# Two-layer model: wave-field mixing, routed-head attention, selective state-space scan, expert MLP

A Trainium2 kernel in raw Bass, and a series of changes to it. Each change is traced through the code, then its result is given.

The kernel is written engine by engine: each `nc.Block()` gives the sync, tensor, scalar, vector and gpsimd engines their own instruction streams, ordered inside the block by named semaphores and joined where the block ends. `layer0` first loads and prepares weights, then loops over four batches, running `wave_branch` and then `head_mixture`, whose pair block projects each 128-token tile through sixteen experts two at a time into PSUM banks 0 to 5. The projection is made in float32r with both operands split into a high and a low part, in three products. `layer1` runs a state-space block and an expert MLP. Its last state-space stage gates eight units, adds the projected tokens to `tok`, and applies two layer norms, `ln3` and `ln4`, in four groups of four tiles: statistics and scaling on the vector engine, the root on gpsimd, and a copy of group 0 into `kept` on the scalar engine between the two norms.

## The inputs

The reference program's inputs, by name, type and shape:

~~~text
L0_attn_x: float32 [4, 2048, 256]
L0_attn_Wqkvg: float32 [1024, 256]
L0_attn_bqkvg: float32 [1024]
L0_attn_wave_frequency: float32 [16]
L0_attn_wave_damping: float32 [16]
L0_attn_wave_phase: float32 [16]
L0_attn_field_coupling: float32 [16, 16]
L0_attn_Wout: float32 [256, 256]
L0_attn_bout: float32 [256]
L0_ffn_sim_matrix: float32 [256, 16]
L0_ffn_gates: float32 [16]
L0_ffn_q_proj: float32 [16, 256, 64]
L0_ffn_k_proj: float32 [16, 256, 64]
L0_ffn_v_proj: float32 [16, 256, 64]
L0_ffn_o_proj: float32 [16, 64, 256]
L1_attn_W_in: float32 [256, 1024]
L1_attn_conv_w: float32 [512, 1, 4]
L1_attn_conv_b: float32 [512]
L1_attn_W_x: float32 [512, 32]
L1_attn_W_dt: float32 [512, 512]
L1_attn_b_dt: float32 [512]
L1_attn_A_log: float32 [16]
L1_attn_D: float32 [512]
L1_attn_W_out: float32 [512, 256]
L1_ffn_router_indices: int32 [512, 2]
L1_ffn_routing_weights: float32 [512, 8]
L1_ffn_gate_up_proj: float32 [8, 256, 512]
L1_ffn_gate_up_proj_bias: float32 [8, 512]
L1_ffn_down_proj: float32 [8, 256, 256]
L1_ffn_down_proj_bias: float32 [8, 256]
~~~

## The kernel

This version passes the check below. Parts that the changes do not touch are left out, as marked.

~~~python
import math
from contextlib import ExitStack
import concourse.bass as bass
from concourse import mybir
F32 = mybir.dt.float32
F32R = mybir.dt.float32r
BF16 = mybir.dt.bfloat16
I32 = mybir.dt.int32
ALU = mybir.AluOpType
ACT = mybir.ActivationFunctionType
AX = mybir.AxisListType
P = 128
BATCH, SEQ, D = 4, 2048, 256
TILES = SEQ // P
CHUNK = 512
CHUNKS = SEQ // CHUNK
KC = D // P
EPS = 1e-5
HEADS, HD, FIELD = 16, 16, 512
LAST = FIELD - 2
EXPERTS, EHD = 16, 64
QKV = 3 * EHD
INNER, STATE, TAPS = 512, 16, 4
KI = INNER // P
MOE_E, MOE_TOK, MOE_F = 8, 512, 256
LIMIT, ALPHA = 7.0, 1.702
MASKED = -1e30
HALF = SEQ // 2
def build_program(nc, t, out):
    kpad = nc.dram_tensor("kernel_rows", (HEADS, 640), F32).ap()
    x2_dram = nc.dram_tensor("x_after_layer0", (BATCH, SEQ, D), F32).ap()
    x2T_dram = nc.dram_tensor("xT_after_layer0", (BATCH, D, SEQ), F32).ap()
    top = ExitStack()
    with top:
        def tile(stack, name, shape, dt=F32):
            return stack.enter_context(nc.sbuf_tensor(name, shape, dt))
        sems = {}
        def sem(name):
            if name not in sems:
                sems[name] = top.enter_context(nc.semaphore(name))
            return sems[name]
# ... lines 42 to 45 left out
        PS = top.enter_context(nc.psum_tensor("PS", [P, 8 * CHUNK], F32))
        def bank(i, n=1):
            return PS[:, i * CHUNK:(i + n) * CHUNK]
# ... lines 49 to 51 left out
        half_pow = tile(top, "half_pow", [P, TILES])
        def layer_norm(name, s, tok, xT=None, tiles=TILES, tr_bank=6):
            stats = tile(s, name + "_stats", [P, tiles, 6])
            mv = tile(s, name + "_mv", [P, tiles, 2])
# ... lines 56 to 60 left out
            class Steps:
                done = norm_done
                copied = tr_copied
                @staticmethod
                def statistics(dve, g):
                    dve.drain()
                    for i in range(4 * g, 4 * g + 4):
                        dve.bn_stats(stats[:, i, :], tok[:, i, :])
                    dve.drain()
                    for i in range(4 * g, 4 * g + 4):
                        dve.bn_aggr(mv[:, i, :], stats[:, i, :])
                    dve.drain()
                    dve.tensor_scalar(var[:, 4 * g:4 * g + 4], mv[:, 4 * g:4 * g + 4, 1], EPS, None,
                                      ALU.add).then_inc(var_ready, 1)
# ... lines 75 to 79 left out
                @staticmethod
                def scale(dve, g):
                    dve.wait_ge(rstd_ready, g + 1)
                    for i in range(4 * g, 4 * g + 4):
                        last = dve.tensor_scalar(tok[:, i, :], tok[:, i, :], mv[:, i, 0:1], rstd[:, i:i + 1],
                                                 ALU.subtract, ALU.mult)
                    last.then_inc(norm_done, 1)
# ... lines 87 to 98 left out
                def copy(act, g):
                    for p in (2 * g, 2 * g + 1):
                        act.wait_ge(tr_ready, p + 1)
                        act.activation(xT[:, :, 256 * p:256 * p + 256],
                                       bank(tr_bank + p % 2).rearrange("p (k n) -> p k n", k=KC),
                                       ACT.Copy).then_inc(tr_copied, 1)
            return Steps
        with nc.Block() as block:
            c0, c1 = sem("const_zeroed"), sem("const_ready")
            @block.gpsimd
            def _(pool):
                pool.memset(ident[:, :], 0.0)
                pool.memset(ones[:, :], 1.0)
                pool.memset(eps_pow[:, :], -0.5)
                pool.memset(half_pow[:, :], 0.5).then_inc(c0, 1)
                pool.wait_ge(c0, 1)
                pool.affine_select(out=ident[:, :], in_=ident[:, :], compare_op=ALU.not_equal, fill=1.0,
                                   base=0, pattern=[[-1, P]], channel_multiplier=1).then_inc(c1, 1)
        layer0(nc, t, out, top, tile, sem, sems, clear, bank, ident, ones, half_pow, layer_norm, kpad, x2_dram,
               x2T_dram)
        layer1(nc, t, out, top, tile, sem, sems, clear, bank, ident, ones, layer_norm, x2_dram, x2T_dram)
def layer0(nc, t, out, top, tile, sem, sems, clear, bank, ident, ones, half_pow, layer_norm, kpad, x2_dram,
           x2T_dram):
    with ExitStack() as L:
        wqkvg = tile(L, "wqkvg", [P, KC, 4 * D])
        wout = tile(L, "wout", [P, KC, D])
        wmoh = [tile(L, "wmoh_" + part, [P, KC, EXPERTS * QKV], F32R) for part in ("hi", "lo")]
        wo = tile(L, "wo", [P, EXPERTS * EHD // P, D])
        bq = tile(L, "bq", [P, 4 * KC])
        bg_half = tile(L, "bg_half", [P, KC])
        bout = tile(L, "bout", [P, D])
        toep = tile(L, "toep", [P, HEADS, FIELD])
        cct = tile(L, "cct", [P, KC, D])
        simn = tile(L, "simn", [P, KC, P])
        gate_sig = tile(L, "gate_sig", [P, EXPERTS])
        causal = tile(L, "causal", [P, P])
        dpad = tile(L, "dpad", [P, 4, HEADS, 32])
        with ExitStack() as s:
            freq, damp, phase = (tile(s, n, [HEADS, 1]) for n in ("freq", "damp", "phase"))
            ti = tile(s, "ti", [HEADS, FIELD], I32)
            tf = tile(s, "tf", [HEADS, FIELD])
            ang = tile(s, "ang", [HEADS, FIELD])
            turns = tile(s, "turns", [HEADS, FIELD])
            decay = tile(s, "decay", [HEADS, FIELD])
            krow = tile(s, "krow", [HEADS, 640])
            sm = tile(s, "sm", [HEADS, 8])
            fc = tile(s, "fc", [HEADS, HEADS])
            fcx = tile(s, "fcx", [HEADS, HEADS, HD])
            dm = tile(s, "dm", [P, HD])
            sim = tile(s, "sim", [P, KC, EXPERTS])
            simsq = tile(s, "simsq", [P, KC, EXPERTS])
            simr = tile(s, "simr", [P, EXPERTS])
            gts = tile(s, "gts", [P, EXPERTS])
            wmoh_in = tile(s, "wmoh_in", [P, KC, EXPERTS * QKV])
            hi_ready = sem("wmoh_hi_ready")
            small, big, c_zero, c_mask = sem("small_loaded"), sem("big_loaded"), sem("dpad_zero"), sem("mask_ready")
            iota_ready, a1, v1 = sem("iota_ready"), sem("setup_act"), sem("setup_dve")
            sq_ready = sem("squares_ready")
            pw, m1, kst, tl = sem("setup_pow"), sem("setup_mm"), sem("kernel_stored"), sem("toep_loaded")
            with nc.Block() as block:
                @block.sync
                def _(sp):
                    for dst, name in ((freq, "wave_frequency"), (damp, "wave_damping"), (phase, "wave_phase")):
                        sp.dma_start(dst[:, :], t[name].rearrange("(h o) -> h o", o=1)).then_inc(small, 16)
                    sp.dma_start(fc[:, :], t["field_coupling"]).then_inc(small, 16)
                    sp.dma_start(sim[:, :, :], t["sim_matrix"].rearrange("(k p) e -> p k e", p=P)).then_inc(small, 16)
                    sp.dma_start(gts[:, :], t["gates"].partition_broadcast(P)).then_inc(small, 16)
                    with nc.allow_non_contiguous_dma(reason="a bias, once"):
                        sp.dma_start(bq[:, :], t["bqkvg"].rearrange("(m p) -> p m", p=P)).then_inc(small, 16)
                    sp.dma_start(bout[:, :], t["bout"].partition_broadcast(P)).then_inc(big, 16)
                    for dst, name in ((wmoh_in, "Wmoh"), (wqkvg, "WqkvgT"), (wout, "WoutT"), (wo, "Wo")):
                        sp.dma_start(dst[:, :, :], t[name].rearrange("(k p) n -> p k n", p=P)).then_inc(big, 16)
                    sp.wait_ge(v1, 6)
                    sp.dma_start(kpad, krow[:, :]).then_inc(kst, 16)
                    sp.wait_ge(kst, 16)
                    sp.dma_start(toep[:, :, :], bass.AP(tensor=kpad.tensor, offset=0,
                                                        ap=[[1, P], [640, HEADS], [1, FIELD]])).then_inc(tl, 16)
                    sp.wait_ge(tl, 16)
                    sp.wait_ge(big, 16 * 5)
                @block.gpsimd
                def _(pool):
                    pool.iota(ti[:, :], pattern=[[1, FIELD]], base=0, channel_multiplier=0).then_inc(iota_ready, 1)
                    pool.memset(dpad[:, :, :, :], 0.0)
                    pool.memset(simn[:, :, EXPERTS:P], 0.0)
                    pool.memset(krow[:, :], 0.0)
                    pool.memset(causal[:, :], 0.0).then_inc(c_zero, 1)
                    pool.wait_ge(c_zero, 1)
                    pool.affine_select(out=causal[:, :], in_=causal[:, :], compare_op=ALU.is_ge, fill=MASKED,
                                       base=0, pattern=[[-1, P]], channel_multiplier=1).then_inc(c_mask, 1)
                    pool.wait_ge(v1, 7)
                    pool.tensor_tensor(simr[:, :], simr[:, :], half_pow[:, 0:EXPERTS], ALU.pow).then_inc(pw, 1)
                @block.scalar
                def _(act):
                    act.wait_ge(small, 16 * 7)
                    act.mul(bg_half[:, :], bq[:, 3 * KC:4 * KC], 0.5)
                    act.activation(gate_sig[:, :], gts[:, :], ACT.Tanh, scale=0.5)
                    act.activation(sm[:, 0:1], damp[:, :], ACT.Abs).then_inc(a1, 1)
                    act.wait_ge(a1, 1)
                    act.activation(sm[:, 1:2], sm[:, 0:1], ACT.Exp, scale=-1.0).then_inc(a1, 1)
                    act.wait_ge(a1, 2)
                    act.activation(sm[:, 2:3], sm[:, 1:2], ACT.Ln, bias=1.0).then_inc(a1, 1)
                    act.wait_ge(v1, 2)
                    act.activation(decay[:, :], tf[:, :], ACT.Exp, scale=sm[:, 3:4]).then_inc(a1, 1)
                    act.wait_ge(v1, 3)
                    act.activation(fc[:, :], fc[:, :], ACT.Exp, accum_out=sm[:, 6:7]).then_inc(a1, 1)
                    act.wait_ge(v1, 4)
                    act.activation(ang[:, :], ang[:, :], ACT.Sin).then_inc(a1, 1)
                    act.wait_ge(big, 16 * 5)
                    act.activation(wmoh[0][:, :, :], wmoh_in[:, :, :], ACT.Copy).then_inc(hi_ready, 1)
                @block.vector
                def _(dve):
                    dve.wait_ge(iota_ready, 1)
                    dve.tensor_copy(tf[:, :], ti[:, :]).then_inc(v1, 1)
                    dve.wait_ge(small, 16 * 7)
                    dve.wait_ge(a1, 3)
                    dve.scalar_tensor_tensor(sm[:, 3:4], damp[:, :], 0.0, sm[:, 2:3], ALU.max, ALU.add)
                    dve.drain()
                    dve.tensor_scalar(sm[:, 3:4], sm[:, 3:4], -1.0, None, ALU.mult).then_inc(v1, 1)
                    dve.reduce_max(sm[:, 4:5], fc[:, :], axis=AX.X)
                    dve.drain()
                    dve.tensor_scalar(fc[:, :], fc[:, :], sm[:, 4:5], None, ALU.subtract).then_inc(v1, 1)
                    two_pi = 2 * math.pi
                    hi = 6.28125
                    mid = float(round((two_pi - hi) * 2 ** 21) / 2 ** 21)
                    lo = two_pi - hi - mid
                    magic = 1.5 * 2 ** 23
                    dve.tensor_scalar(ang[:, :], tf[:, :], freq[:, :], phase[:, :], ALU.mult, ALU.add)
# ... lines 226 to 261 left out
                    dve.wait_ge(m1, 1)
                    dve.tensor_copy(simr[:, :], bank(0)[:, 0:EXPERTS]).then_inc(v1, 1)
                    dve.wait_ge(pw, 1)
                    dve.tensor_scalar(simr[:, :], simr[:, :], 1e-12, None, ALU.max)
                    dve.drain()
                    dve.reciprocal(simr[:, :], simr[:, :])
                    dve.drain()
                    for k in range(KC):
                        dve.tensor_tensor(simn[:, k, 0:EXPERTS], sim[:, k, :], simr[:, :], ALU.mult)
                    dve.wait_ge(m1, 2)
                    for k in range(KC):
                        dve.tensor_tensor(cct[:, k, :].rearrange("p (i d) -> p i d", d=HD),
                                          bank(1 + k)[:, 0:HEADS].unsqueeze(2).broadcast_to([P, HEADS, HD]),
                                          dm[:, :].unsqueeze(1).broadcast_to([P, HEADS, HD]), ALU.mult)
                    dve.wait_ge(hi_ready, 1)
                    dve.tensor_tensor(wmoh[1][:, :, :], wmoh_in[:, :, :], wmoh[0][:, :, :].bitcast(F32), ALU.subtract)
                @block.tensor
                def _(pe):
                    pe.wait_ge(sq_ready, 1)
                    for k in range(KC):
                        last = pe.matmul(bank(0)[:, 0:EXPERTS], ones[:, :], simsq[:, k, :],
                                         start=(k == 0), stop=(k == KC - 1))
                    last.then_inc(m1, 1)
                    fr = fcx[:, :, :].rearrange("i j d -> i (j d)")
                    for k in range(KC):
                        last = pe.matmul(bank(1 + k)[:, 0:HEADS], fr[:, k * P:(k + 1) * P],
                                         ident[0:HEADS, 0:HEADS], start=True, stop=True)
                    last.then_inc(m1, 1)
        outside = set(sems)
        tok = tile(L, "tok", [P, TILES, D])
        xT = tile(L, "xT", [P, KC, SEQ])
        with nc.Fori(0, BATCH) as b:
            with ExitStack() as s:
                wave_branch(nc, t, b, s, tile, sem, bank, ident, tok, xT, wqkvg, bq, bg_half, bout, wout, toep,
                            cct, dpad, layer_norm)
            with ExitStack() as s:
                head_mixture(nc, b, s, tile, sem, bank, ident, half_pow, tok, xT, wmoh, wo, simn, gate_sig, causal,
                             layer_norm, x2_dram, x2T_dram)
            clear(outside)
def wave_branch(nc, t, b, s, tile, sem, bank, ident, tok, xT, wqkvg, bq, bg_half, bout, wout, toep, cct, dpad,
                layer_norm):
    qg = tile(s, "qg", [P, KC, SEQ])
# ... lines 304 to 314 left out
        def _(sp):
            for n in range(CHUNKS):
                at = slice(n * CHUNK, (n + 1) * CHUNK)
                sp.dma_start(xT[:, :, at], t["xT"][b].rearrange("(k p) n -> p k n", p=P)[:, :, at])\
                  .then_inc(x_in[n], 16)
            sp.dma_start(tok[:, :, :], t["x"][b].rearrange("(i p) d -> p i d", p=P)).then_inc(sem("tok_in"), 16)
            sp.wait_ge(sem("tok_in"), 16)
        @block.gpsimd
        def _(pool):
            pool.wait_ge(sem("tok_in"), 16)
            pool.tensor_tensor(tok[:, :, :], tok[:, :, :], bout[:, :].unsqueeze(1).broadcast_to([P, TILES, D]),
                               ALU.add)
        @block.tensor
        def _(pe):
            for u, (c, n) in enumerate(units):
                if c == 0:
                    pe.wait_ge(x_in[n], 16)
                if u >= 2:
                    pe.wait_ge(used, u - 1)
                for kind in range(4):
                    m = kind * KC + c
                    for k in range(KC):
                        last = pe.matmul(bank(4 * (u % 2) + kind), wqkvg[:, k, m * P:(m + 1) * P],
                                         xT[:, k, n * CHUNK:(n + 1) * CHUNK], start=(k == 0), stop=(k == KC - 1))
                last.then_inc(proj, 1)
        @block.scalar
        def _(act):
            for u, (c, n) in enumerate(units):
                act.wait_ge(proj, u + 1)
                if u >= 2:
                    act.wait_ge(used, u - 1)
                w = u % 2
                q, k, g = bank(4 * w), bank(4 * w + 1), bank(4 * w + 3)
                act.activation(tmp[:, w, 0, :], q, ACT.Exp, bias=bq[:, c:c + 1])
                act.activation(tmp[:, w, 1, :], q, ACT.Relu, bias=bq[:, c:c + 1])
                act.activation(tmp[:, w, 2, :], k, ACT.Exp, bias=bq[:, KC + c:KC + c + 1])
                act.activation(tmp[:, w, 3, :], k, ACT.Relu, bias=bq[:, KC + c:KC + c + 1])
                act.activation(tmp[:, w, 4, :], g, ACT.Tanh, bias=bg_half[:, c:c + 1], scale=0.5)\
                   .then_inc(feat, 1)
# ... lines 354 to 381 left out
    with nc.Block() as block:
# ... lines 383 to 417 left out
        def _(act):
            for c in range(KC):
                act.wait_ge(cv, c + 1)
                act.activation(conv[:, c, :], bank(4 + c), ACT.Copy).then_inc(cvc, 1)
            for g in range(TILES // 4):
                ln1.copy(act, g)
        @block.gpsimd
        def _(pool):
            for g in range(TILES // 4):
                ln1.root(pool, g)
        @block.vector
        def _(dve):
            for sc in range(4):
# ... lines 431 to 433 left out
                dve.tensor_copy(dst[:, :, 0, 0:HD], src[:, :, 0, :])
                dve.tensor_copy(dst[:, :, 1, HD:2 * HD], src[:, :, 1, :]).then_inc(trc, 1)
            for m in range(KC):
                dve.wait_ge(fcr, m + 1)
# ... lines 438 to 450 left out
def head_mixture(nc, b, s, tile, sem, bank, ident, half_pow, tok, xT, wmoh, wo, simn, gate_sig, causal,
# ... lines 452 to 466 left out
            def _(pe):
                for i in range(TILES):
                    for k in range(KC):
                        last = pe.matmul(bank(0, 4)[:, i * P:(i + 1) * P], xT[:, k, i * P:(i + 1) * P],
                                         simn[:, k, :], start=(k == 0), stop=(k == KC - 1))
                last.then_inc(lr, 1)
            @block.scalar
            def _(act):
                for i in range(TILES):
                    if i >= 2:
                        act.wait_ge(sr, i - 1)
                    act.activation(sq[:, i % 2, :], tok[:, i, :], ACT.Square, accum_out=ss[:, i:i + 1])\
                       .then_inc(sr, 1)
                act.wait_ge(le, 1)
                act.activation(ex[:, :, :], lg[:, :, :], ACT.Exp).then_inc(lx, 1)
            @block.gpsimd
            def _(pool):
                pool.wait_ge(sr, TILES)
                pool.tensor_tensor(rs[:, :], ss[:, :], half_pow[:, :], ALU.pow).then_inc(sp_, 1)
# ... lines 486 to 518 left out
                dve.drain()
                dve.tensor_tensor(ex[:, :, :], ex[:, :, :], fb[:, :, :], ALU.add)
                dve.drain()
                dve.tensor_reduce(ss[:, :], ex[:, :, :], AX.X, ALU.add)
                dve.drain()
                dve.reciprocal(ss[:, :], ss[:, :])
                dve.drain()
                dve.tensor_tensor(rw[:, :, :], ex[:, :, :], wide(ss[:, :]), ALU.mult)
    with ExitStack() as g:
        acc = tile(g, "acc", [P, 4, QKV])
        acc2 = tile(g, "acc2", [P, 2, QKV])
        qk = tile(g, "qk", [P, 2, 2 * EHD])
        xhi, xlo = (tile(g, n, [P, 2, KC, P], F32R) for n in ("xhi", "xlo"))
        pairs = EXPERTS // 2
        pr, pu, qr, qt, qc, hi, lo = (sem(n) for n in ("pair_ready", "pair_used", "qk_ready", "qk_tr", "qk_copied",
                                                       "x_hi_ready", "x_lo_ready"))
        with nc.Block() as block:
            @block.gpsimd
            def _(pool):
                pool.memset(v[:, :, EHD:P], 0.0)
                for i in range(TILES):
                    pool.wait_ge(hi, i + 1)
                    if i >= 2:
                        pool.wait_ge(pr, pairs * (i - 1))
                    pool.tensor_tensor(xlo[:, i % 2, :, :], xT[:, :, i * P:(i + 1) * P],
                                       xhi[:, i % 2, :, :].bitcast(F32), ALU.subtract).then_inc(lo, 1)
            @block.tensor
            def _(pe):
                def flip(i):
                    pe.wait_ge(qr, i + 1)
                    if i >= 2:
                        pe.wait_ge(qc, i - 1)
                    pe.transpose(bank(6 + i % 2)[0:EHD, 0:P], qk[:, i % 2, 0:EHD], ident[:, :])
                    pe.transpose(bank(6 + i % 2)[0:EHD, P:2 * P], qk[:, i % 2, EHD:2 * EHD], ident[:, :])\
                      .then_inc(qt, 1)
                passes = [(x, part, k) for x, part in ((xhi, 0), (xhi, 1), (xlo, 0)) for k in range(KC)]
                for i in range(TILES):
                    pe.wait_ge(lo, i + 1)
                    for j in range(pairs):
                        n = i * pairs + j
                        if n >= 6:
                            pe.wait_ge(pu, n - 5)
                        for q, (x, part, k) in enumerate(passes):
                            last = pe.matmul(bank(n % 6)[:, 0:2 * QKV], x[:, i % 2, k, :],
                                             wmoh[part][:, k, 2 * j * QKV:(2 * j + 2) * QKV],
                                             start=(q == 0), stop=(q == len(passes) - 1))
                        last.then_inc(pr, 1)
                    if i:
                        flip(i - 1)
                flip(TILES - 1)
            @block.vector
            def _(dve):
                for i in range(TILES):
                    for e in range(EXPERTS):
                        n = i * pairs + e // 2
                        if e % 2 == 0:
                            dve.wait_ge(pr, n + 1)
                        if e % 4 == 0:
                            dve.drain()
                        src = bank(n % 6)[:, (e % 2) * QKV:(e % 2 + 1) * QKV]
                        if e < 4:
                            op = dve.tensor_scalar(acc[:, e, :], src, rw[:, i, e:e + 1], None, ALU.mult)
                        else:
                            op = dve.scalar_tensor_tensor(acc[:, e % 4, :], src, rw[:, i, e:e + 1], acc[:, e % 4, :],
                                                          ALU.mult, ALU.add)
                        if e % 2:
                            op.then_inc(pu, 1)
                    dve.drain()
                    dve.tensor_tensor(acc2[:, :, :], acc[:, 0:2, :], acc[:, 2:4, :], ALU.add)
                    dve.drain()
                    if i >= 2:
                        dve.wait_ge(qt, i - 1)
                    dve.tensor_tensor(v[:, i, 0:EHD], acc2[:, 0, 2 * EHD:QKV], acc2[:, 1, 2 * EHD:QKV], ALU.add)
                    dve.tensor_tensor(qk[:, i % 2, :], acc2[:, 0, 0:2 * EHD], acc2[:, 1, 0:2 * EHD], ALU.add)\
                       .then_inc(qr, 1)
            @block.scalar
            def _(act):
                def round_x(i):
                    if i >= 2:
                        act.wait_ge(pr, pairs * (i - 1))
                    act.activation(xhi[:, i % 2, :, :], xT[:, :, i * P:(i + 1) * P], ACT.Copy).then_inc(hi, 1)
                round_x(0)
                round_x(1)
                for i in range(TILES):
                    if i + 2 < TILES:
                        round_x(i + 2)
                    act.wait_ge(qt, i + 1)
                    act.activation(qT[:, i * P:(i + 1) * P], bank(6 + i % 2)[0:EHD, 0:P], ACT.Copy)
                    act.activation(kT[:, i * P:(i + 1) * P], bank(6 + i % 2)[0:EHD, P:2 * P], ACT.Copy)\
                       .then_inc(qc, 1)
    with ExitStack() as g:
        prob = tile(g, "prob", [P, 2, SEQ])
        probT = tile(g, "probT", [P, 2, CHUNK])
        mx, den = tile(g, "mx", [P, TILES]), tile(g, "den", [P, TILES])
        scale = 1.0 / math.sqrt(EHD)
        sr, mr, pr, tr, tc, pv, orr, ou = (sem(n) for n in (
            "scores_ready", "max_ready", "probs_ready", "probs_tr", "probs_copied", "pv_done", "attn_ready",
            "attn_used"))
        groups = []
        for i in range(TILES):
            groups += [(i, a, min(4, i + 1 - a)) for a in range(0, i + 1, 4)]
        first = {i: min(n for n, x in enumerate(groups) if x[0] == i) for i in range(TILES)}
        first[TILES] = len(groups)
        with nc.Block() as block:
            @block.tensor
            def _(pe):
# ... lines 625 to 641 left out
                for i in range(TILES):
                    pe.wait_ge(pr, i + 1)
                    if i + 1 < TILES:
                        scores(i + 1)
# ... lines 646 to 657 left out
            def _(dve):
                def maximum(i):
# ... lines 660 to 664 left out
                    dve.drain()
                    dve.tensor_scalar(mx[:, i:i + 1], mx[:, i:i + 1], -scale, None, ALU.mult).then_inc(mr, 1)
                maximum(0)
                for i in range(TILES):
# ... lines 669 to 682 left out
            def _(act):
                for i in range(TILES):
                    width = (i + 1) * P
                    act.wait_ge(mr, i + 1)
                    act.activation(prob[:, i % 2, 0:width], bank(0, 4)[:, 0:width], ACT.Exp, bias=mx[:, i:i + 1],
                                   scale=scale, accum_out=den[:, i:i + 1]).then_inc(pr, 1)
    with ExitStack() as g:
        mix = tile(g, "mix", [P, 2, EXPERTS, EHD])
# ... lines 691 to 694 left out
        with nc.Block() as block:
            @block.sync
            def _(sp):
                for g in range(TILES // 4):
                    rows = slice(4 * g * P, 4 * (g + 1) * P)
                    sp.wait_ge(ln2.done, g + 1)
                    sp.dma_start(x2_dram[b][rows, :].rearrange("(i p) d -> p i d", p=P),
                                 tok[:, 4 * g:4 * g + 4, :]).then_inc(st, 16)
                    sp.wait_ge(ln2.copied, 2 * g + 2)
                    sp.dma_start(x2T_dram[b].rearrange("(k p) n -> p k n", p=P)[:, :, rows],
                                 xT[:, :, rows]).then_inc(st, 16)
                sp.wait_ge(st, 2 * 16 * TILES // 4)
            @block.gpsimd
            def _(pool):
                for g in range(TILES // 4):
                    ln2.root(pool, g)
# ... lines 711 to 763 left out
            def _(act):
                for i in range(TILES):
                    for h in range(2):
                        act.wait_ge(tr, 2 * i + h + 1)
                        if i >= 2:
                            act.wait_ge(yr, i - 1)
                        act.activation(mixT[:, i % 2, 4 * h:4 * h + 4, :],
                                       bank(2 * (i % 2) + h).rearrange("p (k n) -> p k n", k=4),
                                       ACT.Copy).then_inc(tc, 1)
                    if i >= 9 and i % 4 == 1:
                        ln2.copy(act, (i - 9) // 4)
                ln2.copy(act, 2)
                ln2.copy(act, 3)
def layer1(nc, t, out, top, tile, sem, sems, clear, bank, ident, ones, layer_norm, x2_dram, x2T_dram):
    with ExitStack() as L:
        kept = tile(L, "kept", [P, MOE_TOK // P, D])
        with ExitStack() as W:
# ... lines 781 to 792 left out
            with nc.Block() as block:
                @block.sync
                def _(sp):
                    for dst, name in ((w_in, "W_in"), (w_dt, "W_dt"), (w_x, "W_x"), (w_out, "W_out")):
                        sp.dma_start(dst[:, :, :], t[name].rearrange("(k p) n -> p k n", p=P)).then_inc(ld, 16)
                    with nc.allow_non_contiguous_dma(reason="vectors, once"):
                        sp.dma_start(cw[:, :, :], t["conv_w"].rearrange("(m p) j -> p m j", p=P)).then_inc(ld, 16)
                        for dst, name in ((cb, "conv_b"), (bdt, "b_dt"), (dskip, "D")):
                            sp.dma_start(dst[:, :], t[name].rearrange("(m p) -> p m", p=P)).then_inc(ld, 16)
                    sp.dma_start(a_neg[:, :], t["A_log"].partition_broadcast(P)).then_inc(ld, 16)
                @block.gpsimd
                def _(pool):
                    pool.memset(pick[:, :, :], 0.0)
                    pool.memset(zero_bf[:, :], 0.0)
                    pool.memset(bc3[:, :], 0.0).then_inc(pz, 1)
                    for part in range(3):
                        pool.wait_ge(pz, part + 1)
                        pool.affine_select(out=pick[:, :, :], in_=pick[:, :, :], compare_op=ALU.not_equal,
                                           fill=1.0, base=-32 * part, pattern=[[-1, 2 * STATE], [0, P]],
                                           channel_multiplier=1).then_inc(pz, 1)
                @block.scalar
                def _(act):
                    act.wait_ge(ld, 16 * 9)
                    act.activation(a_neg[:, :], a_neg[:, :], ACT.Exp).then_inc(av, 1)
                    act.mul(cw[:, :, :], cw[:, :, :], 0.5)
                    act.mul(cb[:, :], cb[:, :], 0.5)
                    act.mul(w_out[:, :, :], w_out[:, :, :], 0.5)
                @block.vector
                def _(dve):
                    dve.wait_ge(av, 1)
                    dve.tensor_scalar(a_neg[:, :], a_neg[:, :], -1.0, None, ALU.mult)
# ... lines 824 to 832 left out
def state_space(nc, b, s, tile, sem, bank, ident, tok, w_in, w_dt, w_x, w_out, cw, cb, bdt, dskip, a_neg, pick, bc3,
# ... lines 834 to 836 left out
    with ExitStack() as g:
# ... lines 838 to 843 left out
        with nc.Block() as block:
            @block.sync
            def _(sp):
                for n in range(CHUNKS):
                    at = slice(n * CHUNK, (n + 1) * CHUNK)
                    sp.dma_start(xT[:, :, at], x2T_dram[b].rearrange("(k p) n -> p k n", p=P)[:, :, at])\
                      .then_inc(x_in[n], 16)
                sp.dma_start(tok[:, :, :], x2_dram[b].rearrange("(i p) d -> p i d", p=P))\
                  .then_inc(sem("tok2_in"), 16)
                sp.wait_ge(sem("tok2_in"), 16)
            @block.gpsimd
            def _(pool):
                pool.memset(xin[:, :, 0:TAPS - 1], 0.0).then_inc(z, 1)
            @block.tensor
            def _(pe):
                for m in range(KI):
                    if m >= 2:
                        pe.wait_ge(cp, m - 1)
                    for n in range(CHUNKS):
                        if m == 0:
                            pe.wait_ge(x_in[n], 16)
                        for k in range(KC):
                            last = pe.matmul(bank(4 * (m % 2) + n), w_in[:, k, m * P:(m + 1) * P],
                                             xT[:, k, n * CHUNK:(n + 1) * CHUNK], start=(k == 0), stop=(k == KC - 1))
                    last.then_inc(pr, 1)
            @block.scalar
            def _(act):
                def tanh(m):
                    act.wait_ge(cv, m + 1)
                    if m >= 2:
                        act.wait_ge(uu, m - 1)
                    act.activation(th[:, m % 2, :], xc[:, m % 2, :], ACT.Tanh).then_inc(tr, 1)
                for m in range(KI):
                    act.wait_ge(pr, m + 1)
                    if m >= 2:
                        act.wait_ge(uu, m - 1)
                    act.activation(xc[:, m % 2, :], bank(4 * (m % 2), 4), ACT.Identity,
                                   bias=cb[:, m:m + 1], scale=cw[:, m, TAPS - 1:TAPS])
                    act.activation(xin[:, m % 2, TAPS - 1:], bank(4 * (m % 2), 4), ACT.Copy).then_inc(cp, 1)
                    if m:
                        tanh(m - 1)
                tanh(KI - 1)
# ... lines 886 to 905 left out
    with ExitStack() as g:
        bc = tile(g, "bc", [2 * STATE, SEQ])
        mid = tile(g, "mid", [2 * STATE, SEQ], BF16)
        DT = [4, 0, 4, 0]
        bcr, bcc, dr, mn, ln, du = (sem(n) for n in ("bc_ready", "bc_copied", "dt_mm", "dt_min", "dt_ln", "dt_used"))
        with nc.Block() as block:
# ... lines 912 to 929 left out
            def _(act):
                act.wait_ge(bcr, 1)
                act.activation(bc[:, :], bank(0, 4)[0:2 * STATE, :], ACT.Copy).then_inc(bcc, 1)
                for m in range(KI):
                    act.wait_ge(mn, m + 1)
                    act.activation(dtu[:, m, :], dtu[:, m, :], ACT.Exp).then_inc(ln, 1)
                    act.wait_ge(ln, 2 * m + 1)
                    act.activation(dtu[:, m, :], dtu[:, m, :], ACT.Ln, bias=1.0).then_inc(ln, 1)
# ... lines 938 to 963 left out
    with ExitStack() as g:
# ... lines 965 to 975 left out
        Y, BS, CS = 0, 4, 6
        rounds = [(pair, half) for pair in range(KI // 2) for half in range(2)]
        N = STATE
        with nc.Block() as block:
# ... lines 980 to 1024 left out
            def _(act):
                for d in range(2):
                    act.sem_inc(sv[d], 1)
                for g_, (pair, half) in enumerate(rounds):
                    o = g_ * N
                    def decay(n, d):
                        act.activation(da[:, d, :], dt[:, 2 * pair + d, half * HALF:(half + 1) * HALF], ACT.Exp,
                                       scale=a_neg[:, bass.ds(n, 1)]).then_inc(ar[d], 1)
                    def save(n, d):
                        act.wait_ge(sd[d], n + (o + 1))
                        act.activation(state[:, 2 * pair + d, bass.ds(n, 1)], h[:, d, HALF - 1:HALF], ACT.Copy)\
                           .then_inc(sv[d], 1)
                    def copy_c(n):
                        act.wait_ge(cr, n + (o + 1))
                        act.wait_ge(hr[1], n + (o + 1))
                        act.activation(c_sb[:, :], bank(CS, 2), ACT.Copy).then_inc(cc, 1)
                    decay(0, 1)
                    decay(0, 0)
# ... lines 1043 to 1051 left out
            def _(pool):
                for d in range(2):
                    pool.sem_inc(hr[d], 1)
                for g_ in range(len(rounds)):
                    o = g_ * N
                    with pool.Fori(0, N) as n:
                        now = pool.snap(n + (o + 1))
                        pool.wait_ge(cc, now)
                        pool.wait_ge(sd[1], now)
                        pool.wait_ge(yr[1], now)
                        pool.tensor_tensor(hc[:, 1, :], h[:, 1, :], c_sb[:, :], ALU.mult).then_inc(hr[1], 1)
# ... lines 1063 to 1103 left out
    with ExitStack() as g:
# ... lines 1105 to 1110 left out
        with nc.Block() as block:
            @block.tensor
            def _(pe):
# ... lines 1114 to 1122 left out
                for u, (n, h) in enumerate(units):
                    if u >= 3:
                        pe.wait_ge(zu, u - 2)
                    for j in range(2):
                        m = 2 * h + j
                        for k in range(KC):
                            last = pe.matmul(bank(2 * (u % 3) + j), w_in[:, k, INNER + m * P:INNER + (m + 1) * P],
                                             xT[:, k, n * CHUNK:(n + 1) * CHUNK], start=(k == 0), stop=(k == KC - 1))
                    last.then_inc(pr, 1)
                    if n and h:
                        project(n - 1)
                project(CHUNKS - 1)
            @block.scalar
            def _(act):
                def keep():
                    act.wait_ge(ln3.done, 1)
                    act.activation(kept[:, :, :], tok[:, 0:MOE_TOK // P, :], ACT.Copy).then_inc(kp, 1)
                for u in range(len(units)):
                    act.wait_ge(pr, u + 1)
                    if u >= 2:
                        act.wait_ge(zu, u - 1)
                    act.activation(th[:, u % 2, :, :], bank(2 * (u % 3), 2).rearrange("p (j n) -> p j n", j=2),
                                   ACT.Tanh, scale=0.5).then_inc(tr, 1)
                    if u == 5:
                        keep()
            @block.gpsimd
            def _(pool):
                for g in range(TILES // 4):
                    ln3.root(pool, g)
                    if g:
                        ln4.root(pool, g - 1)
                ln4.root(pool, TILES // 4 - 1)
            @block.vector
            def _(dve):
                def gate(u):
                    n, h = units[u]
                    at = slice(n * CHUNK, (n + 1) * CHUNK)
# ... lines 1160 to 1163 left out
                    dve.drain()
                    dve.tensor_tensor(dt[:, 2 * h:2 * h + 2, at], dt[:, 2 * h:2 * h + 2, at], th[:, u % 2, :, :],
                                      ALU.mult).then_inc(zu, 1)
                def second_statistics(g):
                    if g == 0:
                        dve.wait_ge(kp, 1)
                    ln4.statistics(dve, g)
                gate(0)
                gate(1)
                for g in range(TILES // 4):
                    if g + 1 < CHUNKS:
                        gate(2 * g + 2)
                        gate(2 * g + 3)
                    for i in range(4 * g, 4 * g + 4):
                        dve.wait_ge(mm, i + 1)
                        dve.tensor_tensor(tok[:, i, :], tok[:, i, :], bank(6 + i % 2)[:, 0:D], ALU.add)\
                           .then_inc(su, 1)
                        if g and i % 4 == 0:
                            ln3.scale(dve, g - 1)
                        if g and i % 4 == 1:
                            second_statistics(g - 1)
                        if g > 1 and i % 4 == 2:
                            ln4.scale(dve, g - 2)
                    ln3.statistics(dve, g)
                last = TILES // 4 - 1
                ln4.scale(dve, last - 1)
                ln3.scale(dve, last)
                second_statistics(last)
                ln4.scale(dve, last)
            @block.sync
            def _(sp):
                for g in range(TILES // 4):
                    sp.wait_ge(ln4.done, g + 1)
                    sp.dma_start(out[b][4 * g * P:4 * (g + 1) * P, :].rearrange("(i p) d -> p i d", p=P),
                                 tok[:, 4 * g:4 * g + 4, :]).then_inc(st, 16)
                sp.wait_ge(st, 16 * TILES // 4)
def experts(nc, t, out, s, tile, sem, bank, ident, ones, tok, layer_norm):
    MT = MOE_TOK // P
    st = sem("moe_out_stored")
    ln5 = layer_norm("ln5", s, tok, tiles=MT)
    gup = tile(s, "gup", [P, KC, MOE_E, 2, MOE_F])
# ... lines 1205 to 1220 left out
    with nc.Block() as block:
        @block.sync
        def _(sp):
            for k in range(KC):
                rows = slice(k * P, (k + 1) * P)
                sp.dma_start(gup[:, k, :, :, :].rearrange("p e g f -> p e (g f)"),
                             t["gate_up"][:, rows, :].rearrange("e p n -> p e n")).then_inc(ld, 16)
                sp.dma_start(down[:, k, :, :], t["down"][:, rows, :].rearrange("e p n -> p e n")).then_inc(ld, 16)
            with nc.allow_non_contiguous_dma(reason="biases, once"):
                sp.dma_start(gub[:, :, :, :].rearrange("p e g k -> p (e g k)"),
                             t["gate_up_bias"].rearrange("(x p) -> p x", p=P)).then_inc(ld, 16)
            sp.dma_start(db[:, :, :], t["down_bias"].rearrange("(o e) d -> o e d", o=1)).then_inc(ld, 16)
            sp.dma_start(ri[:, :, :], t["router_indices"].rearrange("(i p) k -> p i k", p=P)).then_inc(ld, 16)
            sp.dma_start(rwt[:, :, :], t["routing_weights"].rearrange("(i p) e -> p i e", p=P)).then_inc(ld, 16)
            sp.wait_ge(ln5.done, 1)
            sp.dma_start(out[0, 0:MOE_TOK, :].rearrange("(i p) d -> p i d", p=P), tok[:, 0:MT, :]).then_inc(st, 16)
            sp.wait_ge(st, 16)
        @block.gpsimd
        def _(pool):
            pool.memset(two[:, :], 2.0).then_inc(sem("two_ready"), 1)
            ln5.root(pool, 0)
# ... lines 1242 to 1273 left out
        def _(act):
            act.wait_ge(tr, 1)
            act.activation(x3T[:, :, :], bank(0, 2).rearrange("p (k n) -> p k n", k=KC), ACT.Copy).then_inc(tc, 1)
            for e in range(MOE_E):
                act.wait_ge(gm, e + 1)
                act.activation(th[:, e % 2, :, :], gate[:, e % 2, :, :], ACT.Tanh, scale=ALPHA / 2).then_inc(gt, 1)
        @block.vector
        def _(dve):
# ... lines 1282 to 1360 left out
def kernel(**inputs):
# ... lines 1362 to 1366 left out
    for name, a in _layout(inputs).items():
        a = _np.ascontiguousarray(a)
        arrays[f"in_{name}"] = a
        args[name] = nc.dram_tensor(f"in_{name}", a.shape, mybir.dt.from_np(a.dtype), kind="ExternalInput").ap()
    out = nc.dram_tensor("out", (BATCH, SEQ, D), F32, kind="ExternalOutput").ap()
# ... lines 1372 to 1375 left out
~~~

## The check

Each version is built for the chip and then run in the instruction-level simulator with its race detector on. The run must end, and the outputs must be finite and agree with the reference within bounds. A version can fail by a data race (a PSUM bank conflict among them), a semaphore race, a deadlock, NaN or inf, wrong values, a read of memory that it has not written, or a refusal by the build. The simulator fills memory that was never written with NaN and refuses most reads of bytes that still belong to an earlier tile.

## Change 1, to the kernel above

~~~diff
--- before.py
+++ after.py
@@ -3,7 +3,6 @@
 import concourse.bass as bass
 from concourse import mybir
 F32 = mybir.dt.float32
-F32R = mybir.dt.float32r
 BF16 = mybir.dt.bfloat16
 I32 = mybir.dt.int32
 ALU = mybir.AluOpType
@@ -122,7 +121,7 @@
     with ExitStack() as L:
         wqkvg = tile(L, "wqkvg", [P, KC, 4 * D])
         wout = tile(L, "wout", [P, KC, D])
-        wmoh = [tile(L, "wmoh_" + part, [P, KC, EXPERTS * QKV], F32R) for part in ("hi", "lo")]
+        wmoh = tile(L, "wmoh", [P, KC, EXPERTS * QKV])
         wo = tile(L, "wo", [P, EXPERTS * EHD // P, D])
         bq = tile(L, "bq", [P, 4 * KC])
         bg_half = tile(L, "bg_half", [P, KC])
@@ -149,8 +148,6 @@
             simsq = tile(s, "simsq", [P, KC, EXPERTS])
             simr = tile(s, "simr", [P, EXPERTS])
             gts = tile(s, "gts", [P, EXPERTS])
-            wmoh_in = tile(s, "wmoh_in", [P, KC, EXPERTS * QKV])
-            hi_ready = sem("wmoh_hi_ready")
             small, big, c_zero, c_mask = sem("small_loaded"), sem("big_loaded"), sem("dpad_zero"), sem("mask_ready")
             iota_ready, a1, v1 = sem("iota_ready"), sem("setup_act"), sem("setup_dve")
             sq_ready = sem("squares_ready")
@@ -166,7 +163,7 @@
                     with nc.allow_non_contiguous_dma(reason="a bias, once"):
                         sp.dma_start(bq[:, :], t["bqkvg"].rearrange("(m p) -> p m", p=P)).then_inc(small, 16)
                     sp.dma_start(bout[:, :], t["bout"].partition_broadcast(P)).then_inc(big, 16)
-                    for dst, name in ((wmoh_in, "Wmoh"), (wqkvg, "WqkvgT"), (wout, "WoutT"), (wo, "Wo")):
+                    for dst, name in ((wqkvg, "WqkvgT"), (wout, "WoutT"), (wmoh, "Wmoh"), (wo, "Wo")):
                         sp.dma_start(dst[:, :, :], t[name].rearrange("(k p) n -> p k n", p=P)).then_inc(big, 16)
                     sp.wait_ge(v1, 6)
                     sp.dma_start(kpad, krow[:, :]).then_inc(kst, 16)
@@ -203,8 +200,6 @@
                     act.activation(fc[:, :], fc[:, :], ACT.Exp, accum_out=sm[:, 6:7]).then_inc(a1, 1)
                     act.wait_ge(v1, 4)
                     act.activation(ang[:, :], ang[:, :], ACT.Sin).then_inc(a1, 1)
-                    act.wait_ge(big, 16 * 5)
-                    act.activation(wmoh[0][:, :, :], wmoh_in[:, :, :], ACT.Copy).then_inc(hi_ready, 1)
                 @block.vector
                 def _(dve):
                     dve.wait_ge(iota_ready, 1)
@@ -273,8 +268,6 @@
                         dve.tensor_tensor(cct[:, k, :].rearrange("p (i d) -> p i d", d=HD),
                                           bank(1 + k)[:, 0:HEADS].unsqueeze(2).broadcast_to([P, HEADS, HD]),
                                           dm[:, :].unsqueeze(1).broadcast_to([P, HEADS, HD]), ALU.mult)
-                    dve.wait_ge(hi_ready, 1)
-                    dve.tensor_tensor(wmoh[1][:, :, :], wmoh_in[:, :, :], wmoh[0][:, :, :].bitcast(F32), ALU.subtract)
                 @block.tensor
                 def _(pe):
                     pe.wait_ge(sq_ready, 1)
@@ -528,20 +521,12 @@
         acc = tile(g, "acc", [P, 4, QKV])
         acc2 = tile(g, "acc2", [P, 2, QKV])
         qk = tile(g, "qk", [P, 2, 2 * EHD])
-        xhi, xlo = (tile(g, n, [P, 2, KC, P], F32R) for n in ("xhi", "xlo"))
         pairs = EXPERTS // 2
-        pr, pu, qr, qt, qc, hi, lo = (sem(n) for n in ("pair_ready", "pair_used", "qk_ready", "qk_tr", "qk_copied",
-                                                       "x_hi_ready", "x_lo_ready"))
+        pr, pu, qr, qt, qc = (sem(n) for n in ("pair_ready", "pair_used", "qk_ready", "qk_tr", "qk_copied"))
         with nc.Block() as block:
             @block.gpsimd
             def _(pool):
                 pool.memset(v[:, :, EHD:P], 0.0)
-                for i in range(TILES):
-                    pool.wait_ge(hi, i + 1)
-                    if i >= 2:
-                        pool.wait_ge(pr, pairs * (i - 1))
-                    pool.tensor_tensor(xlo[:, i % 2, :, :], xT[:, :, i * P:(i + 1) * P],
-                                       xhi[:, i % 2, :, :].bitcast(F32), ALU.subtract).then_inc(lo, 1)
             @block.tensor
             def _(pe):
                 def flip(i):
@@ -551,17 +536,15 @@
                     pe.transpose(bank(6 + i % 2)[0:EHD, 0:P], qk[:, i % 2, 0:EHD], ident[:, :])
                     pe.transpose(bank(6 + i % 2)[0:EHD, P:2 * P], qk[:, i % 2, EHD:2 * EHD], ident[:, :])\
                       .then_inc(qt, 1)
-                passes = [(x, part, k) for x, part in ((xhi, 0), (xhi, 1), (xlo, 0)) for k in range(KC)]
                 for i in range(TILES):
-                    pe.wait_ge(lo, i + 1)
                     for j in range(pairs):
                         n = i * pairs + j
                         if n >= 6:
                             pe.wait_ge(pu, n - 5)
-                        for q, (x, part, k) in enumerate(passes):
-                            last = pe.matmul(bank(n % 6)[:, 0:2 * QKV], x[:, i % 2, k, :],
-                                             wmoh[part][:, k, 2 * j * QKV:(2 * j + 2) * QKV],
-                                             start=(q == 0), stop=(q == len(passes) - 1))
+                        for k in range(KC):
+                            last = pe.matmul(bank(n % 6)[:, 0:2 * QKV], xT[:, k, i * P:(i + 1) * P],
+                                             wmoh[:, k, 2 * j * QKV:(2 * j + 2) * QKV],
+                                             start=(k == 0), stop=(k == KC - 1))
                         last.then_inc(pr, 1)
                     if i:
                         flip(i - 1)
@@ -593,15 +576,7 @@
                        .then_inc(qr, 1)
             @block.scalar
             def _(act):
-                def round_x(i):
-                    if i >= 2:
-                        act.wait_ge(pr, pairs * (i - 1))
-                    act.activation(xhi[:, i % 2, :, :], xT[:, :, i * P:(i + 1) * P], ACT.Copy).then_inc(hi, 1)
-                round_x(0)
-                round_x(1)
                 for i in range(TILES):
-                    if i + 2 < TILES:
-                        round_x(i + 2)
                     act.wait_ge(qt, i + 1)
                     act.activation(qT[:, i * P:(i + 1) * P], bank(6 + i % 2)[0:EHD, 0:P], ACT.Copy)
                     act.activation(kT[:, i * P:(i + 1) * P], bank(6 + i % 2)[0:EHD, P:2 * P], ACT.Copy)\
~~~

The change drops the two-part float32r split of the expert projection and multiplies `xT` by a single float32 `wmoh`, removing `xhi`, `xlo`, `wmoh_in` and their semaphores. Two things are to be checked: whether `xT` and `wmoh` are completely written before the tensor engine's pair matmuls read them without a wait on `lo`, and whether every wait that remains has an increment that reaches its count.

`wmoh` is now one tile of `L`, 2 by 3072 float32 per partition, filled whole by the entry `(wmoh, "Wmoh")`. That load is one of five on `big`, and `sp.wait_ge(big, 16 * 5)` keeps the setup block open until all 80 counts have come. `xT` is written by `ln1.copy`, eight slices of 256 columns covering 2048, in a block of `wave_branch` that ends before `head_mixture` starts; its next writer, `ln2.copy`, sits in a later block. Both operands are complete and stay unchanged during the pair matmuls.

With 16 experts `pairs` is 8, so `pr` and `pu` each get 128 increments; the largest waits are 128 on `pr` and 122 on `pu`. `qr`, `qt` and `qc` each get 16; the waits reach 16, 16 and 14. The increment of `pr` sits on the second of two matmuls, which covers both, because the Trainium skill's page "TensorE: Matmul & The Clock Gate" states that MATMULs complete in program order. `hi`, `lo` and `hi_ready` lose their waits together with their increments, so no wait is left without its count.

Verdict: it passes the check.

Result: the version passed the check.

## Change 2, on top of change 1

~~~diff
--- before.py
+++ after.py
@@ -1118,7 +1118,7 @@
                         act.wait_ge(zu, u - 1)
                     act.activation(th[:, u % 2, :, :], bank(2 * (u % 3), 2).rearrange("p (j n) -> p j n", j=2),
                                    ACT.Tanh, scale=0.5).then_inc(tr, 1)
-                    if u == 5:
+                    if u == 3:
                         keep()
             @block.gpsimd
             def _(pool):
~~~

The change moves the scalar engine's call of `keep()` from after unit 5 of the gate loop to after unit 3. Two things are to be checked: whether `ln3.done` can reach 1 without any `tr` increment that the scalar engine issues after `keep()`, and whether `kept` is copied from group 0 of `tok` after `ln3.scale` and before `ln4.scale` rewrites it.

When the scalar engine enters `keep()` it has issued the Tanh of units 0 to 3, so `tr` stands at 4, and `act.wait_ge(ln3.done, 1)` now blocks the Tanh of unit 4. `ln3.done` is raised by `ln3.scale(dve, 0)`, which the vector engine reaches in trip `g = 1` at token 4. In front of it stand `gate(4)` and `gate(5)`. `gate(4)` multiplies by `th[:, 0, :, :]` of unit 4, which only that blocked Tanh produces and signals through `tr`.

So the scalar engine waits for `ln3.done`, its increment waits behind `gate(4)`, and `gate(4)` waits for the fifth `tr`, queued behind `keep()`. The others run dry: the vector engine has added tokens 0 to 3, `su` stays at 4, and the tensor engine cannot reuse bank 6 for token 6 without token 4's add. gpsimd stops at `ln3.root` of group 1, whose statistics come later still.

For the second place, `ln3.done` orders the copy after `ln3.scale`, and the wait on `kp` in `second_statistics(0)` precedes `ln4.scale`. That order is right, but the copy is never issued.

Verdict: it deadlocks.

Result: the version deadlocked.

~~~text
DeadlockException: Deadlock detected!
simulate(): machine quiescent with 49 timeline(s) still parked — deadlock:
  core 0 I-4675: parked on DeviceAcquire { device: Engine { engine: PE, component: WAIT_STAGE }, role: OTHER, parts: DeviceParts { mask: 65535, mode: 0 } }
  core 0 I-4675: parked on SemWait { wait: SyncWait { sync_type: semaphore, id: 206, ant_name: Some("out_used"), wait_mode: sem_ge_imm, wait_value: Some(5), wait_reg: None }, receive_overhead_ns: 29 }
  core 0 I-4676: parked on DeviceAcquire { device: Engine { engine: PE, component: WAIT_STAGE }, role: OTHER, parts: DeviceParts { mask: 65535, mode: 0 } }
  core 0 I-4677: parked on DeviceAcquire { device: Engine { engine: PE, component: WAIT_STAGE }, role: OTHER, parts: DeviceParts { mask: 65535, mode: 0 } }
[cut]
~~~

## Change 3, to the kernel above

~~~diff
--- before.py
+++ after.py
@@ -1143,8 +1143,7 @@
                         act.wait_ge(zu, u - 1)
                     act.activation(th[:, u % 2, :, :], bank(2 * (u % 3), 2).rearrange("p (j n) -> p j n", j=2),
                                    ACT.Tanh, scale=0.5).then_inc(tr, 1)
-                    if u == 5:
-                        keep()
+                keep()
             @block.gpsimd
             def _(pool):
                 for g in range(TILES // 4):
@@ -1178,18 +1177,19 @@
                         dve.wait_ge(mm, i + 1)
                         dve.tensor_tensor(tok[:, i, :], tok[:, i, :], bank(6 + i % 2)[:, 0:D], ALU.add)\
                            .then_inc(su, 1)
-                        if g and i % 4 == 0:
-                            ln3.scale(dve, g - 1)
-                        if g and i % 4 == 1:
-                            second_statistics(g - 1)
-                        if g > 1 and i % 4 == 2:
-                            ln4.scale(dve, g - 2)
                     ln3.statistics(dve, g)
+                    if g:
+                        ln3.scale(dve, g - 1)
+                        if g > 1:
+                            second_statistics(g - 2)
+                        if g > 2:
+                            ln4.scale(dve, g - 3)
                 last = TILES // 4 - 1
-                ln4.scale(dve, last - 1)
                 ln3.scale(dve, last)
+                second_statistics(last - 1)
                 second_statistics(last)
-                ln4.scale(dve, last)
+                for g in range(last - 2, last + 1):
+                    ln4.scale(dve, g)
             @block.sync
             def _(sp):
                 for g in range(TILES // 4):
~~~

The change calls `keep()` after the whole gate loop and moves the vector engine's `ln3.scale`, `second_statistics` and `ln4.scale` behind `ln3.statistics`, the latter two a group later. Two things are to be checked: whether the vector engine's order satisfies gpsimd's alternating `ln3.root` and `ln4.root` without a cyclic wait, and whether every `gate` that `keep()` depends on precedes the first wait on `kp`.

gpsimd's queue reads `ln3.root` 0, `ln3.root` 1, `ln4.root` 0, `ln3.root` 2, `ln4.root` 1, `ln3.root` 3, `ln4.root` 2, `ln4.root` 3. On the vector engine `ln3.scale` 0 and 1 follow `ln3.statistics` 1 and 2. `ln3.scale` 2, whose root stands behind `ln4.root` 0, comes in trip 3 after `second_statistics(0)` of trip 2. `ln3.scale` 3, whose root stands behind `ln4.root` 1, comes after `second_statistics(1)` of trip 3. Every `ln4.scale` follows the statistics its root needs, so each scale waits only for work whose inputs are already issued. Each `statistics` opens with `dve.drain()`, which orders its reads of `tok` after the scaling writes; the Trainium skill's page "VectorE: DVE Perf Modes" says queue order alone does not.

`keep()` now stands behind all eight Tanh instructions and waits for `ln3.done` at 1, raised in trip 1. Gates 6 and 7 open trip 2, and the last Tanh waits for `pr` at 8 and for `zu` at 6, which gates 0 to 5 give. The first wait on `kp` is `second_statistics(0)`, at the end of trip 2, behind all eight gates. `ln4.scale(0)` comes a trip later, so `kept` is copied before group 0 is rewritten.

Verdict: it passes the check.

Result: the version passed the check.
